# A change to a kernel

A Trainium2 kernel in Tile for eight cores. Each change is traced through the code before it is run; then its result is given, and at the end why.

## The inputs

From the reference program:

~~~python
kernel_name = 'mk_macaron_d1_jaxref_r4_ffece8'
~~~

The reference program's inputs, by name, type and shape, before any split over the cores:

~~~text
L0_attn_x: bfloat16 [1, 4096, 256]
L0_attn_w_in_local: bfloat16 [768, 256]
L0_attn_b_in_local: bfloat16 [768]
L0_attn_w_out_local: bfloat16 [256, 256]
L0_attn_b_out_local: bfloat16 [256]
L0_attn_w_in_global: bfloat16 [768, 256]
L0_attn_b_in_global: bfloat16 [768]
L0_attn_w_out_global: bfloat16 [256, 256]
L0_attn_b_out_global: bfloat16 [256]
L0_ffn_gate_weight: bfloat16 [32, 256]
L0_ffn_e_score_correction_bias: bfloat16 [32]
L0_ffn_experts_gate_up: bfloat16 [32, 256, 256]
L0_ffn_experts_down: bfloat16 [32, 256, 128]
L0_ffn_shared_gate_w: bfloat16 [256, 256]
L0_ffn_shared_up_w: bfloat16 [256, 256]
L0_ffn_shared_down_w: bfloat16 [256, 256]
~~~

## The kernel

This version passes the check below.

~~~python
from concourse import mybir, library_config
import concourse.bass as bass
from concourse.masks import make_identity
BF = mybir.dt.bfloat16
F16 = mybir.dt.float16
F32 = mybir.dt.float32
ALU = mybir.AluOpType
ACTF = mybir.ActivationFunctionType
AXX = mybir.AxisListType.X
PE = mybir.EngineType.PE
POOL = mybir.EngineType.Pool
ACTE = mybir.EngineType.Activation
DVE = mybir.EngineType.DVE
AX = ("core_a", "core_b", "hbm")
GROUP = [list(range(8))]
NEG = -3.0e38
BIG = 1.0e30
NP = 17
def input_shard_spec():
    return {"L0_attn_x": (None, AX, None)}
class K:
    pass
class Norm:
    def __init__(self, k, x):
        self.k, self.x = k, x
        self.hi = k.wk.tile([128, 2, 256], F16, name="ln_hi", tag="ln_hi", bufs=3)
        self.st = k.wk.tile([128, 2, 6], F32, name="ln_st", bufs=3)
        self.mv = k.wk.tile([128, 2, 2], F32, name="ln_mv", bufs=3)
        self.rs = k.wk.tile([128, 2, 2], F32, name="ln_rs", bufs=3)
    def stat(self, t):
        self.k.nc.vector.bn_stats(self.st[:, t, :], self.x[:, t, :])
    def scale(self, lo=0, hi=2):
        nc, mv = self.k.nc, self.mv
        for t in range(lo, hi):
            nc.vector.bn_aggr(mv[:, t, :], self.st[:, t, :])
        nc.vector.tensor_scalar(mv[:, lo:hi, 1:2], mv[:, lo:hi, 1:2], 1e-5, None, ALU.add)
        nc.gpsimd.tensor_tensor(self.rs[:, lo:hi, 0:1], mv[:, lo:hi, 1:2], self.k.mhalf[:, lo:hi].unsqueeze(2), ALU.pow)
    def apply(self, t):
        self.k.nc.vector.tensor_scalar(self.hi[:, t, :], self.x[:, t, :], self.mv[:, t, 0:1], self.rs[:, t, 0:1],
                                       ALU.subtract, ALU.mult)
    def apply_act(self, t):
        self.k.nc.scalar.activation(self.hi[:, t, :], self.x[:, t, :], ACTF.Identity, bias=self.rs[:, t, 1:2], scale=self.rs[:, t, 0:1])
    def neg(self):
        self.k.nc.vector.scalar_tensor_tensor(self.rs[:, :, 1:2], self.mv[:, :, 0:1], -1.0, self.rs[:, :, 0:1], ALU.mult, ALU.mult)
    def shift(self, apply=False):
        if apply:
            for t in range(2):
                self.apply_act(t)
                yield
        self.full = []
        for t in range(2):
            f = self.k.wk.tile([128, 256], F32, name="ln_full", bufs=4)
            self.k.nc.scalar.activation(f[:], self.x[:, t, :], ACTF.Identity, bias=self.rs[:, t, 1:2], scale=self.rs[:, t, 0:1])
            self.full.append(f)
            yield
    def wide(self):
        self.full = []
        for t in range(2):
            f = self.k.wk.tile([128, 256], F32, name="ln_full", bufs=4)
            self.k.nc.vector.tensor_scalar(f[:], self.x[:, t, :], self.mv[:, t, 0:1], self.rs[:, t, 0:1], ALU.subtract, ALU.mult)
            self.full.append(f)
    def low(self, eng=None):
        self.lo = self.k.wk.tile([128, 2, 256], F16, name="ln_lo", bufs=2)
        for t in range(2):
            (eng or self.k.nc.vector).tensor_sub(self.lo[:, t, :], self.full[t][:], self.hi[:, t, :])
            yield
    def gen(self, stats=True):
        if stats:
            for t in range(2):
                self.stat(t)
                yield
        self.scale()
        yield
        yield
        for t in range(2):
            self.apply(t)
            yield
    def run(self):
        for _ in self.gen():
            pass
        return self.hi
def drain(g):
    for _ in g:
        pass
def to_T(k, src, name, bufs=2, act=False, tag="a"):
    nc = k.nc
    dst = k.wk.tile([128, 2, 256], F16, name=name, bufs=bufs)
    ps = k.ps.tile([128, 2, 256], F16, name="ps_t", tag=tag, bufs=3)
    for t in range(2):
        for c in range(2):
            nc.tensor.transpose(ps[:, c, t * 128:(t + 1) * 128], src[:, t, c * 128:(c + 1) * 128], k.ident[:])
    (nc.scalar.copy if act else nc.vector.tensor_copy)(dst[:], ps[:])
    return dst
def router(k, hiT, lo, name):
    nc, wk = k.nc, k.wk
    v = nc.vector
    loT = to_T(k, lo, "loT", act=True)
    yield
    lg = k.ps.tile([128, 2, 32], F32, name="ps_lg", tag="a", bufs=3)
    for t in range(2):
        n = 0
        for src in (hiT, loT):
            for c in range(2):
                nc.tensor.matmul(lg[:, t, :], src[:, c, t * 128:(t + 1) * 128], k.gw[:, c, :], start=(n == 0), stop=(n == 3))
                n += 1
    th = wk.tile([128, 2, 32], F32, name="r_th", bufs=2)
    nc.scalar.activation(th[:], lg[:], ACTF.Tanh, scale=0.5)
    s = wk.tile([128, 2, 32], F32, name="r_s", bufs=2)
    nc.scalar.activation(s[:], th[:], ACTF.Copy, bias=0.5, scale=0.5)
    yield
    f = wk.tile([128, 2, 32], F32, name="r_f", bufs=2)
    v.scalar_tensor_tensor(f[:], th[:], 0.5, k.rb[:], ALU.mult, ALU.add)
    yield
    f4 = f[:].rearrange("p t (g j) -> p t g j", j=4)
    gm = wk.tile([128, 2, 8], F32, name="r_gm", bufs=2)
    v.tensor_reduce(gm[:], f4, AXX, ALU.max)
    yield
    g8 = wk.tile([128, 2, 8], F32, name="r_g8", bufs=2)
    for t in range(2):
        v.max(g8[:, t, :], gm[:, t, :])
    yield
    v.memset(g8[:, :, 4:8], NEG)
    yield
    g2 = wk.tile([128, 2, 8], F32, name="r_g2", bufs=2)
    for t in range(2):
        v.match_replace(g2[:, t, :], g8[:, t, :], gm[:, t, :], BIG)
    yield
    fm = wk.tile([128, 2, 32], F32, name="r_fm", bufs=2)
    v.scalar_tensor_tensor(fm[:].rearrange("p t (g j) -> p t g j", j=4), g2[:].unsqueeze(3).to_broadcast([128, 2, 8, 4]),
                           0.1 * BIG, f4, ALU.is_ge, ALU.mult)
    yield
    t8 = wk.tile([128, 2, 8], F32, name="r_t8", bufs=2)
    for t in range(2):
        v.max(t8[:, t, :], fm[:, t, :])
    yield
    v.memset(t8[:, :, 6:8], NEG)
    yield
    f2 = wk.tile([128, 2, 32], F32, name="r_f2", bufs=2)
    for t in range(2):
        v.match_replace(f2[:, t, :], t8[:, t, :], fm[:, t, :], BIG)
    yield
    tw = wk.tile([128, 2, 32], F32, name="r_tw", bufs=2)
    v.scalar_tensor_tensor(tw[:], f2[:], 0.1 * BIG, s[:], ALU.is_ge, ALU.mult)
    yield
    sm = wk.tile([128, 2], F32, name="r_sm", bufs=2)
    v.tensor_reduce(sm[:], tw[:], AXX, ALU.add)
    yield
    v.tensor_scalar(sm[:], sm[:], 1e-20, None, ALU.add)
    yield
    v.reciprocal(sm[:], sm[:])
    yield
    c = wk.tile([128, 2, 32], F16, name="r_c", bufs=2)
    v.scalar_tensor_tensor(c[:], tw[:], 2.5, sm[:].unsqueeze(2).to_broadcast([128, 2, 32]), ALU.mult, ALU.mult)
    k.c[name] = c
def weights_row(k, c, name):
    nc, wk = k.nc, k.wk
    ps = k.ps.tile([32, 256], F16, name="ps_c", tag="a", bufs=3)
    for t in range(2):
        nc.tensor.transpose(ps[:, t * 128:(t + 1) * 128], c[:, t, :], k.ident[:])
    cT = wk.tile([32, 256], F16, name="r_cT", bufs=2)
    nc.vector.tensor_copy(cT[:], ps[:])
    row = wk.tile([1, 32 * 256], F16, name="r_row", bufs=1)
    k.rowq.dma_start(out=row[:].rearrange("o (e t) -> o e t", e=32), in_=cT[:])
    k.row[name] = row
def spread(k, name, lo, hi):
    cb = k.cb.setdefault(name, [])
    for n in range(lo, hi):
        t = k.wk.tile([128, 4, 256], F16, name="f_cb", bufs=10)
        k.nc.gpsimd.partition_broadcast(t[:], k.row[name][0:1, n * 1024:(n + 1) * 1024])
        cb.append(t)
def warm(k, n):
    p = k.ps.tile([128, 256], F32, name="ps_warm", tag="y", bufs=1)
    for _ in range(n):
        k.nc.tensor.matmul(p[:], k.ident[:], k.fill[:], start=True, stop=True)
def tick(k, n, jobs=None):
    jobs = k.jobs if jobs is None else jobs
    while jobs and n:
        try:
            next(jobs[0])
            n -= 1
        except StopIteration:
            jobs.pop(0)
class Half:
    def __init__(self, k, name):
        self.k, self.name, self.m = k, name, {}
        self.y = None
    def gu(self, p, hiT, ahead, tags):
        k = self.k
        nc = k.nc
        g, u = (k.ps.tile([128, 2, 256], F32, name=f"ps_{n}{tag}", tag=tag, bufs=(3 if tag == "g" else 1)) for n, tag in zip("gu", tags))
        for o, r in ((g, 0), (u, 1)):
            for i in range(2):
                for c in range(2):
                    if p == 0:
                        w = (k.sg if r == 0 else k.su)[:, c, i * 128:(i + 1) * 128]
                    else:
                        b = (2 * p - 2 + i) * 256 + r * 128
                        w = k.gT[:, c, b:b + 128]
                    nc.tensor.matmul(o[:, i, :], w, hiT[:, c, :], start=(c == 0), stop=(c == 1))
        ahead()
        sg = k.wk.tile([128, 2, 256], F16, name="f_sg", bufs=3)
        nc.scalar.activation(sg[:], g[:], ACTF.Silu)
        tick(k, 1, k.ajobs)
        m = k.wk.tile([128, 2, 256], F16, name="f_m", bufs=22)
        nc.vector.tensor_tensor(m[:], u[:], sg[:], ALU.mult)
        tick(k, 3)
        self.m[p] = m
    def scale(self, p):
        k = self.k
        if p == 0:
            return self.m[p]
        h = self.m[p]
        e = 2 * p - 2
        k.nc.vector.tensor_tensor(h[:], h[:], k.cb[self.name][e // 4][:, e % 4:e % 4 + 2, :], ALU.mult)
        tick(k, 1)
        return h
    def down(self, ps):
        k = self.k
        if self.y is None:
            self.y = [k.ps.tile([128, 256], F32, name=f"ps_y{t}", tag="yo"[t], bufs=1) for t in range(2)]
        hs = {p: self.m[p] for p in ps}
        for t in range(2):
            for p in ps:
                for i in range(2):
                    w = k.sd[:, i, :] if p == 0 else k.dT[:, (2 * p - 2 + i) * 256:(2 * p - 1 + i) * 256]
                    k.nc.tensor.matmul(self.y[t][:], hs[p][:, i, t * 128:(t + 1) * 128], w,
                                       start=(p == 0 and i == 0), stop=(p == NP - 1 and i == 1))
    def residual(self, x, dt, name, ts=(0, 1)):
        if ts[0] == 0:
            self.r = self.k.sb.tile([128, 2, 256], dt, name=name)
        r = self.r
        for t in ts:
            self.k.nc.vector.scalar_tensor_tensor(r[:, t, :], self.y[t][:], 0.5, x[:, t, :], ALU.mult, ALU.add)
        return r
def moe(k, hiT, events, names, s0=17, s1=18):
    H = [Half(k, names[0]), Half(k, names[1])]
    end = 2 * NP - 1
    plan = {s0: [0]}
    nxt = 1
    for n in range(s1, end):
        cap = nxt + 4 if nxt < NP else min(NP + n - 23, end - 7)
        plan[n] = []
        while nxt < (min(cap, NP) if nxt < NP else cap):
            plan[n].append(nxt)
            nxt += 1
    plan[end] = list(range(nxt, end + 1))
    order = list(range(2 * NP))
    for n in range(2 * NP):
        def ahead():
            must = max(plan.get(n + 1, []) + plan.get(n, []) + [-1])
            c = 0
            while order and order[0] < n and (order[0] <= must or (n > 22 and c < 1)):
                q = order.pop(0)
                H[q // NP].scale(q % NP)
                c += 1
        H[n // NP].gu(n % NP, hiT[n // NP], ahead, ["gggyo"[j % 5] for j in (2 * n, 2 * n + 1)] if n < s0 else "gg")
        if n == 2 * NP - 1:
            H[1].scale(NP - 1)
        for ev in events.get(n, ()):
            ev(H)
        for h in range(2):
            ps = [q % NP for q in plan.get(n, []) if q // NP == h]
            if ps:
                H[h].down(ps)
    return H
class Local:
    def __init__(self, k, xT, tag):
        self.k, self.xT, self.tag = k, xT, tag
        self.qk, self.av, self.PT, self.S, self.mx = ([None] * 4 for _ in range(5))
    def bank(self, shape, dt, name, tag="a"):
        return self.k.ps.tile(shape, dt, name=name, tag=tag, bufs=3)
    def proj(self, ms, dve=(), tag="a"):
        k, nc = self.k, self.k.nc
        for m in ms:
            p = self.bank([128, 256], F32, "ps_qk", tag)
            for c in range(2):
                nc.tensor.matmul(p[:], k.wil[:, c, m * 128:(m + 1) * 128], self.xT[:, c, :], start=(c == 0), stop=(c == 1))
            o = k.wk.tile([128, 256], F16, name=f"a_qk{m}", bufs=2)
            if m in dve:
                nc.vector.tensor_scalar(o[:], p[:], k.bl[:, m:m + 1], None, ALU.add)
            else:
                nc.scalar.activation(o[:], p[:], ACTF.Identity, bias=k.bl[:, m:m + 1])
            self.qk[m] = o
    def values(self):
        k, nc = self.k, self.k.nc
        p = self.bank([128, 2, 256], F32, "ps_v")
        for t in range(2):
            for c in range(2):
                nc.tensor.matmul(p[:, t, :], self.xT[:, c, t * 128:(t + 1) * 128], k.wil[:, c, 512:768], start=(c == 0), stop=(c == 1))
        self.v = k.v1[self.tag]
        nc.scalar.copy(self.v[:, :, :, 0:32], p[:].rearrange("p t (a d) -> p t a d", d=32))
    def each(self, r, f):
        ro = slice(32 * r, 32 * r + 32)
        for t in range(2):
            for j in range(2):
                for i in range(2):
                    tok = slice(t * 128 + 64 * i, t * 128 + 64 * i + 64)
                    f(slice(64 * i, 64 * i + 64), 2 * t + j, self.qk[j][ro, tok], self.qk[2 + j][ro, tok])
    def scores(self, *rs):
        k, nc = self.k, self.k.nc
        for r in rs:
            S = self.bank([128, 4, 64], F32, "ps_S")
            self.each(r, lambda sl, n, a, b: nc.tensor.matmul(S[sl, n, :], a, b, start=True, stop=True, skip_group_check=True))
            self.S[r] = S
    def top(self, *rs):
        k, nc = self.k, self.k.nc
        for r in rs:
            self.mx[r] = k.wk.tile([128, 4], BF, name="a_mx", bufs=8)
            nc.vector.tensor_reduce(self.mx[r][:], self.S[r][:], AXX, ALU.max, negate=True)
    def turned(self, *rs):
        k, nc = self.k, self.k.nc
        for r in rs:
            S = self.bank([128, 4, 64], F32, "ps_ST")
            self.each(r, lambda sl, n, a, b: nc.tensor.matmul(S[sl, n, :], b, a, start=(n == 0), stop=False, skip_group_check=True))
            for n in range(4):
                for i in range(2):
                    sl = slice(64 * i, 64 * i + 64)
                    nc.tensor.matmul(S[sl, n, :], self.mx[r][sl, n:n + 1].to_broadcast([64, 64]), k.ident[sl, sl],
                                     start=False, stop=(n == 3), skip_group_check=True)
            self.S[r] = S
    def probs(self, *rs):
        k, nc = self.k, self.k.nc
        for r in rs:
            e = k.wk.tile([128, 4, 64], F16, name="a_PT", bufs=8)
            nc.scalar.activation(e[:], self.S[r][:], ACTF.Exp, scale=32 ** -0.5)
            self.PT[r] = e
    def mix(self, t):
        k, nc = self.k, self.k.nc
        if t == 0:
            self.ao = k.wk.tile([128, 2, 256], F16, name="a_o", bufs=2)
        b = self.bank([128, 8, 33], F32, "ps_av")
        for r in range(4):
            for j in range(2):
                a = 4 * j + r
                for i in range(2):
                    sl = slice(64 * i, 64 * i + 64)
                    nc.tensor.matmul(b[sl, a, :], self.PT[r][sl, 2 * t + j, :], self.v[sl, t, a, :],
                                     start=True, stop=True, skip_group_check=True)
        self.av[t] = b
    def norm(self, t):
        k, nc = self.k, self.k.nc
        b = self.av[t]
        rc = k.wk.tile([128, 8, 1], F32, name="a_rc", bufs=2)
        nc.vector.reciprocal(rc[:], b[:, :, 32:33])
        nc.vector.tensor_tensor(self.ao[:, t, :].rearrange("p (a d) -> p a d", d=32), b[:, :, 0:32],
                                rc[:].to_broadcast([128, 8, 32]), ALU.mult)
    def turn(self):
        self.aoT = to_T(self.k, self.ao, "a_oT", act=True)
    def out(self):
        k, nc = self.k, self.k.nc
        self.o = self.bank([128, 2, 256], F32, "ps_o")
        for t in range(2):
            for j in range(2):
                nc.tensor.matmul(self.o[:, t, :], self.aoT[:, j, t * 128:(t + 1) * 128], k.wol[:, j, :],
                                 start=(t == 0 and j == 0), stop=False, skip_group_check=True)
    def globals(self, half, g):
        k, nc = self.k, self.k.nc
        for t in range(2):
            tt = 2 * half + t
            nc.tensor.matmul(self.o[:, t, :], k.ind2[:, tt * 128:(tt + 1) * 128], g[:], start=False, stop=True, skip_group_check=True)
    def finish(self, x1, norm, other=None):
        k, nc = self.k, self.k.nc
        for t in range(2):
            nc.vector.tensor_add(norm.x[:, t, :], self.o[:, t, :], x1[:, t, :])
            yield
            norm.stat(t)
            yield
            norm.scale(t, t + 1)
            yield
            if other and t == 0:
                other.top(3)
def segment_means(k, hi, half):
    nc = k.nc
    p = k.ps.tile([128, 2, 2, 2], F32, name="ps_gm", tag="a", bufs=3)
    for t in range(2):
        for c in range(2):
            nc.tensor.matmul(p[:, c, t, :], hi[:, t, c * 128:(c + 1) * 128], k.ind[:], start=True, stop=True, skip_group_check=True)
    nc.vector.tensor_copy(k.mine[:].rearrange("p (c s) -> p c s", c=2)[:, :, 4 * half:4 * half + 4],
                          p[:].rearrange("p c t s -> p c (t s)"))
def global_attention(k):
    nc, sb, wk = k.nc, k.sb, k.wk
    def bank(shape, dt, name):
        return k.ps.tile(shape, dt, name=name, tag="g", bufs=3)
    m2 = k.mine[:].rearrange("p (c s) -> p c s", c=2)
    mT = sb.tile([128, 2, 64], F16, name="g_mT")
    nc.vector.tensor_copy(mT[:].rearrange("p c (r s) -> p c r s", r=8), k.every[:].rearrange("p r (c s) -> p c r s", c=2))
    pk = bank([128, 2, 72], F32, "ps_gk")
    for m in range(2):
        for c in range(2):
            nc.tensor.matmul(pk[:, m, 0:8], k.wig[:, c, m * 128:(m + 1) * 128], m2[:, c, :], start=(c == 0), stop=(c == 1))
    for m in range(2):
        for c in range(2):
            nc.tensor.matmul(pk[:, m, 8:72], k.wig[:, c, 256 + m * 128:256 + (m + 1) * 128], mT[:, c, :], start=(c == 0), stop=(c == 1))
    yield
    for m in range(2):
        nc.vector.tensor_scalar(k.gq[:, m, 0:8], pk[:, m, 0:8], k.bg[:, m:m + 1], 0.125, ALU.add, ALU.mult)
    kk = sb.tile([128, 2, 64], F16, name="g_k")
    nc.vector.tensor_tensor(kk[:], pk[:, :, 8:72], k.bg[:, 2:4].unsqueeze(2).to_broadcast([128, 2, 64]), ALU.add)
    S = bank([128, 64], F32, "ps_gS")
    for a in range(4):
        m, sl = a // 2, slice(64 * (a % 2), 64 * (a % 2) + 64)
        nc.tensor.matmul(S[32 * a:32 * a + 32, :], k.gq[sl, m, :], kk[sl, m, :], start=True, stop=True, skip_group_check=True)
    yield
    mx = wk.tile([128, 1], F32, name="g_mx")
    nc.vector.tensor_reduce(mx[:], S[:], AXX, ALU.max, negate=True)
    pv = bank([64, 256], F32, "ps_gv")
    for c in range(2):
        nc.tensor.matmul(pv[:], mT[:, c, :], k.wig[:, c, 512:768], start=(c == 0), stop=(c == 1))
    e = wk.tile([128, 64], F32, name="g_e")
    sm = wk.tile([128, 1], F32, name="g_sm")
    nc.scalar.activation(e[:], S[:], ACTF.Exp, bias=mx[:], accum_out=sm[:])
    yield
    rc = wk.tile([128, 1], F32, name="g_rc")
    nc.vector.reciprocal(rc[:], sm[:])
    e2 = wk.tile([128, 64], F16, name="g_e2")
    nc.vector.tensor_scalar(e2[:], e[:], rc[:], None, ALU.mult)
    pp = bank([64, 128], F16, "ps_gP")
    nc.tensor.transpose(pp[:], e2[:], k.ident[:])
    v = sb.tile([64, 256], F16, name="g_v")
    nc.scalar.copy(v[:], pv[:])
    yield
    PT = wk.tile([64, 128], F16, name="g_PT")
    nc.vector.tensor_copy(PT[:], pp[:])
    po = bank([128, 2, 8], F32, "ps_go")
    for a in range(4):
        nc.tensor.matmul(po[64 * (a % 2):64 * (a % 2) + 64, a // 2, :], v[:, a * 64:a * 64 + 64], PT[:, 32 * a:32 * a + 8],
                         start=True, stop=True, skip_group_check=True)
    yield
    o = wk.tile([128, 2, 8], F16, name="g_o")
    nc.vector.tensor_copy(o[:], po[:])
    pg = bank([8, 256], F32, "ps_gg")
    for m in range(2):
        nc.tensor.matmul(pg[:], o[:, m, :], k.wog[:, m, :], start=(m == 0), stop=(m == 1))
    yield
    g = wk.tile([8, 256], F16, name="g_g")
    nc.vector.tensor_add(g[:], pg[:], k.bo[:])
    k.g = g
def kernel(tc, ins, outs):
    nc = tc.nc
    k = K()
    k.nc, k.tc = nc, tc
    k.row, k.cb, k.c = {}, {}, {}
    k.jobs, k.ajobs = [], []
    out = outs[0]
    I = {n[3:]: a for n, a in ins.items()}
    with tc.sbuf_pool(name="cst", bufs=1) as cst, tc.sbuf_pool(name="sb", bufs=1) as k.sb, \
            tc.sbuf_pool(name="wk", bufs=1) as k.wk, tc.psum_pool(name="ps", bufs=1) as k.ps, \
            tc.manual_schedule(engines={PE, POOL, ACTE, DVE}):
        x0 = []
        for h in range(2):
            t = cst.tile([128, 2, 256], BF, name=f"x0{h}")
            (nc.sync, nc.scalar)[h].dma_start(out=t[:], in_=I["attn_x"][0, h * 256:(h + 1) * 256, :].rearrange("(t p) h -> p t h", p=128))
            x0.append(t)
        nc.scalar.preload_act_table_set("silu_and_others")
        k.ident = cst.tile([128, 128], F16, name="ident")
        make_identity(nc, k.ident[:])
        k.fill = cst.tile([128, 256], F16, name="fill")
        nc.vector.memset(k.fill[:], 0.0)
        k.mhalf = cst.tile([128, 2], F32, name="mhalf")
        nc.gpsimd.memset(k.mhalf[:], -0.5)
        rbb = cst.tile([128, 32], BF, name="rbb")
        nc.scalar.dma_start(out=rbb[:], in_=I["ffn_e_score_correction_bias"][:].partition_broadcast(128))
        def wT(name, ap, rows, cols):
            t = cst.tile([128, cols // 128, rows], BF, name=name)
            nc.sync.dma_start_transpose(out=t[:], in_=ap)
            return t
        k.sg = wT("sgw", I["ffn_shared_gate_w"][:], 256, 256)
        k.su = wT("suw", I["ffn_shared_up_w"][:], 256, 256)
        k.gT = cst.tile([128, 2, 32 * 256], BF, name="gT")
        k.dT = cst.tile([128, 32 * 256], BF, name="dT")
        gf = I["ffn_experts_gate_up"][:].rearrange("e r h -> (e r) h")
        df = I["ffn_experts_down"][:].rearrange("e h i -> (e h) i")
        def load(kind, e0, n):
            a, b = e0 * 256, (e0 + n) * 256
            if kind == "g":
                nc.sync.dma_start_transpose(out=k.gT[:, :, a:b], in_=gf[a:b, :])
            else:
                nc.sync.dma_start_transpose(out=k.dT[:, a:b].unsqueeze(1), in_=df[a:b, :])
        load("g", 0, 2)
        load("g", 2, 2)
        k.gw = wT("gw", I["ffn_gate_weight"][:], 32, 256)
        for e0 in range(4, 32, 4):
            load("g", e0, 4)
        k.sd = wT("sdw", I["ffn_shared_down_w"][:], 256, 256)
        for e0 in range(0, 32, 8):
            load("d", e0, 8)
        k.wil = wT("wil", I["attn_w_in_local"][:], 768, 256)
        k.wol = wT("wol", I["attn_w_out_local"][:], 256, 256)
        k.wig = wT("wig", I["attn_w_in_global"][:], 768, 256)
        k.wog = wT("wog", I["attn_w_out_global"][:], 256, 256)
        k.gq = cst.tile([128, 2, 32], F16, name="g_q")
        k.v1 = {h: cst.tile([128, 2, 8, 33], F16, name=f"v1{h}") for h in "oy"}
        k.ind2 = cst.tile([8, 512], F16, name="ind2")
        k.ind = cst.tile([128, 2], F16, name="ind")
        k.rb = cst.tile([128, 2, 32], F32, name="rb")
        k.mine = k.sb.tile([128, 16], F16, name="g_mine")
        k.every = k.sb.tile([128, 8, 16], F16, name="g_every")
        nc.gpsimd.memset(k.ind2[:], 1.0)
        nc.gpsimd.affine_select(out=k.ind2[:], in_=k.ind2[:], compare_op=ALU.is_ge, fill=0.0, base=0, pattern=[[1, 512]], channel_multiplier=-64)
        nc.gpsimd.affine_select(out=k.ind2[:], in_=k.ind2[:], compare_op=ALU.is_ge, fill=0.0, base=63, pattern=[[-1, 512]], channel_multiplier=64)
        N = {"a": Norm(k, x0[0]), "b": Norm(k, x0[1])}
        N["a"].run()
        warm(k, 18)
        hiT = [to_T(k, N["a"].hi, "hiT"), None]
        N["a"].neg()
        drain(N["a"].shift())
        N["b"].run()
        N["b"].neg()
        nc.gpsimd.load_library(library_config.all_libraries[10])
        nc.gpsimd.memset(k.gq[:], 0.0)
        for h in "oy":
            nc.gpsimd.memset(k.v1[h][:, :, :, 32:33], 1.0)
        nc.gpsimd.memset(k.ind[:], 0.0)
        for i in range(2):
            nc.gpsimd.memset(k.ind[64 * i:64 * i + 64, i:i + 1], 1.0 / 64)
        blb = cst.tile([128, 2, 6], BF, name="blb")
        for n, nm in enumerate(("attn_b_in_local", "attn_b_in_global")):
            nc.sync.dma_start(out=blb[:, n, :], in_=I[nm][:].rearrange("(m p) -> p m", p=128))
        bob = cst.tile([8, 2, 256], BF, name="bo2")
        nc.sync.dma_start(out=bob[:, 0, :], in_=I["attn_b_out_local"][:].partition_broadcast(8))
        nc.sync.dma_start(out=bob[:, 1, :], in_=I["attn_b_out_global"][:].partition_broadcast(8))
        def biases():
            blf = cst.tile([128, 2, 6], F32, name="blf")
            nc.vector.tensor_copy(blf[:], blb[:])
            k.bl, k.bg = blf[:, 0, :], blf[:, 1, :]
            k.bo = cst.tile([8, 256], F32, name="bo")
            k.vb = cst.tile([128, 2, 2, 8], BF, name="vb")
            nc.vector.tensor_copy(k.vb[:], blb[:, :, 4:6].unsqueeze(3).to_broadcast([128, 2, 2, 8]))
            nc.vector.tensor_add(k.bo[:], bob[:, 0, :], bob[:, 1, :])
        def out_bias(H):
            p = k.ps.tile([8, 256], F32, name="ps_vb", tag="a", bufs=3)
            for n, w in enumerate((k.wol, k.wog)):
                for j in range(2):
                    nc.tensor.matmul(p[:], k.vb[:, n, j, :], w[:, j, :], start=(n == 0 and j == 0), stop=(n == 1 and j == 1))
            nc.vector.tensor_add(k.bo[:], k.bo[:], p[:])
        ctx = {}
        def begin(h, name, nm):
            def f(H):
                ctx[name] = router(k, ctx["hiT"][h], N[nm].lo, name)
                next(ctx[name])
            return f
        def logits(name):
            def f(H):
                next(ctx[name])
                k.jobs.append(ctx[name])
            return f
        def end(name, n=8):
            def f(H):
                while ctx[name] in k.jobs:
                    tick(k, 1)
                weights_row(k, k.c[name], name)
                spread(k, name, 0, n)
            return f
        def bg(make):
            return lambda H: k.jobs.append(make())
        k.rowq = nc.gpsimd
        ctx["hiT"] = hiT
        drain(N["a"].low())
        def bshift(H):
            k.ajobs.append(N["b"].shift())
        def first(H):
            nc.vector.tensor_scalar(k.rb[:], rbb[:].unsqueeze(1).to_broadcast([128, 2, 32]), 0.5, None, ALU.add)
            begin(0, "1A", "a")(H)
        def lowB(H):
            while k.ajobs:
                tick(k, 1, k.ajobs)
            drain(N["b"].low(nc.gpsimd))
        def TB(H):
            hiT[1] = to_T(k, N["b"].hi, "hiT")
        x1 = [None, None]
        xT = [None, None]
        loc = [None, None]
        def x1A(H):
            x1[0] = H[0].residual(x0[0], F32, "x1A")
            N["c"] = Norm(k, x1[0])
            k.jobs.append(N["c"].gen())
        def a1(H):
            while k.jobs:
                tick(k, 1)
            biases()
            xT[0] = to_T(k, N["c"].hi, "xT", act=True)
            segment_means(k, N["c"].hi, 0)
            loc[0] = Local(k, xT[0], "o")
        def P(*ms):
            return lambda H: loc[0].proj(ms)
        def S(r):
            def f(H):
                loc[0].scores(r)
                loc[0].top(r)
            return f
        def rest(H):
            spread(k, "1B", 4, 8)
        ev = {2: [first], 4: [logits("1A"), bshift], 11: [lowB], 12: [end("1A")], 14: [TB], 15: [begin(1, "1B", "b")], 16: [logits("1B")],
              21: [end("1B", 4)], 22: [x1A], 26: [a1, rest], 27: [P(0, 2)], 28: [P(1, 3), lambda H: loc[0].values()],
              29: [S(0), out_bias], 30: [S(1)], 31: [S(2)], 32: [S(3)]}
        H = moe(k, hiT, ev, ("1A", "1B"))
        nc.scalar.preload_act_table_set("natural_log_exp_and_others")
        A = loc[0]
        for r in range(4):
            A.turned(r)
            A.probs(r)
        for t in range(2):
            x1[1] = H[1].residual(x0[1], F32, "x1B", (t,))
            if t == 0:
                N["d"] = Norm(k, x1[1])
            N["d"].stat(t)
            N["d"].scale(t, t + 1)
        N["d"].apply(0)
        N["d"].apply(1)
        warm(k, 5)
        segment_means(k, N["d"].hi, 1)
        with tc.collective(replica_groups=GROUP, shared_outs=[k.every[:]], sems=1) as cc:
            (recv,) = cc.sems
            cc.remote_dma_broadcast_einops(k.every[:], k.mine[:], remote_sem=recv, repeat="R p f -> S p R f")
            cc.wait_inc(recv, 16, acquire=[k.every[:]])
        xT[1] = to_T(k, N["d"].hi, "xT", act=True)
        A.mix(0)
        A.mix(1)
        A.norm(0)
        B = loc[1] = Local(k, xT[1], "y")
        B.proj([0, 2], (2,))
        B.proj([1, 3], (3,), "g")
        A.norm(1)
        B.values()
        B.scores(0, 1)
        ga = global_attention(k)
        next(ga)
        B.top(0, 1)
        A.turn()
        B.scores(2)
        warm(k, 3)
        next(ga)
        next(ga)
        B.top(2)
        B.turned(0)
        B.probs(0)
        warm(k, 4)
        next(ga)
        A.out()
        next(ga)
        B.scores(3)
        next(ga)
        x2 = [k.sb.tile([128, 2, 256], F32, name=f"x2{h}") for h in range(2)]
        N["e"], N["f"] = Norm(k, x2[0]), Norm(k, x2[1])
        warm(k, 5)
        drain(ga)
        A.globals(0, k.g)
        drain(A.finish(x1[0], N["e"], B))
        B.turned(1)
        B.probs(1)
        warm(k, 4)
        B.turned(2, 3)
        B.probs(2, 3)
        nc.scalar.preload_act_table_set("silu_and_others")
        B.mix(0)
        B.mix(1)
        ps = k.ps.tile([128, 2, 256], F16, name="ps_t", tag="g", bufs=3)
        hiT2 = [k.wk.tile([128, 2, 256], F16, name="hiT", bufs=2), None]
        for t in range(2):
            N["e"].apply(t)
            for c in range(2):
                nc.tensor.transpose(ps[:, c, t * 128:(t + 1) * 128], N["e"].hi[:, t, c * 128:(c + 1) * 128], k.ident[:])
            warm(k, 4)
            (nc.scalar.copy, nc.vector.tensor_copy)[t](hiT2[0][:, :, t * 128:(t + 1) * 128], ps[:, :, t * 128:(t + 1) * 128])
        N["e"].neg()
        drain(N["e"].shift())
        drain(N["e"].low(nc.gpsimd))
        B.norm(0)
        B.norm(1)
        k.rowq = nc.sync
        ctx["hiT"] = hiT2
        every = [k.sb.tile([128, 8, 2, 256], BF, name="every0")]
        final = [k.sb.tile([128, 8, 256], BF, name=f"final{t}") for t in range(2)]
        def store(h, t, src, engs):
            o = out[0].rearrange("(r x) h -> x r h", r=8)[h * 256 + t * 128:h * 256 + t * 128 + 128]
            w = 8 // len(engs)
            for n, e in enumerate(engs):
                e.dma_start(out=o[:, n * w:(n + 1) * w, :], in_=src[:, n * w:(n + 1) * w, :])
        def spread_rows(cc, sem, dst, src):
            cc.remote_dma_broadcast_einops(dst, src, remote_sem=sem, repeat="R p f -> S p R f")
        def x3A(H):
            x3 = H[0].residual(x2[0], BF, "x3A")
            with tc.collective(replica_groups=GROUP, shared_outs=[every[0][:]], sems=1) as cc:
                spread_rows(cc, cc.sems[0], every[0][:].rearrange("p r t h -> p r (t h)"), x3[:].rearrange("p t h -> p (t h)"))
                cc.wait_inc(cc.sems[0], 16, acquire=[every[0][:]])
            for t in range(2):
                store(0, t, every[0][:, :, t, :], [nc.sync])
        def last(Hb):
            with tc.collective(replica_groups=GROUP, shared_outs=[e[:] for e in final], sems=2) as cc:
                for t in range(2):
                    x3 = Hb.residual(x2[1], BF, "x3B", (t,))
                    spread_rows(cc, cc.sems[t], final[t][:], x3[:, t, :])
                for t in range(2):
                    cc.wait_inc(cc.sems[t], 16, acquire=[final[t][:]])
            for t in range(2):
                store(1, t, final[t][:], [nc.sync, nc.scalar])
        def rowsB(H):
            B.out()
            B.globals(1, k.g)
        def normB(H):
            ctx["f"] = B.finish(x1[1], N["f"])
            k.jobs.append(ctx["f"])
        def TB2(H):
            hiT2[1] = to_T(k, N["f"].hi, "hiT")
        def lowF(H):
            while k.ajobs:
                tick(k, 1, k.ajobs)
            drain(N["f"].low(nc.gpsimd))
        def fshift(H):
            while ctx["f"] in k.jobs:
                tick(k, 1)
            N["f"].neg()
            k.ajobs.append(N["f"].shift(True))
        ev = {0: [lambda H: B.turn()], 1: [begin(0, "2A", "e")], 2: [rowsB, normB], 3: [logits("2A")], 6: [fshift], 11: [TB2], 13: [lowF], 14: [end("2A")],
              15: [begin(1, "2B", "f")], 16: [logits("2B")], 21: [end("2B")], 22: [x3A]}
        H = moe(k, hiT2, ev, ("2A", "2B"))
        last(H[1])
~~~

## The check

Each version is built for the chip and then run in the instruction-level simulator with its race detector on. The run must end, and the outputs must be finite and agree with the reference within bounds. A version can fail by a data race, a semaphore race, a deadlock, NaN or inf, wrong values, a read of memory that it has not written, or a refusal by the build. The simulator fills memory that was never written with NaN and refuses most reads of bytes that still belong to an earlier tile. Tile gives a tile its slot at its first write; tiles of one tag take their slots in the order in which the code first writes them, while other ready work may be reordered; a deadlock over slots is found when the kernel is built.

## Change 1, to the kernel above

~~~diff
--- before.py
+++ after.py
@@ -451,36 +451,38 @@
             t = cst.tile([128, 2, 256], BF, name=f"x0{h}")
             (nc.sync, nc.scalar)[h].dma_start(out=t[:], in_=I["attn_x"][0, h * 256:(h + 1) * 256, :].rearrange("(t p) h -> p t h", p=128))
             x0.append(t)
-        nc.scalar.preload_act_table_set("silu_and_others")
         k.ident = cst.tile([128, 128], F16, name="ident")
         make_identity(nc, k.ident[:])
         k.fill = cst.tile([128, 256], F16, name="fill")
         nc.vector.memset(k.fill[:], 0.0)
         k.mhalf = cst.tile([128, 2], F32, name="mhalf")
         nc.gpsimd.memset(k.mhalf[:], -0.5)
-        rbb = cst.tile([128, 32], BF, name="rbb")
-        nc.scalar.dma_start(out=rbb[:], in_=I["ffn_e_score_correction_bias"][:].partition_broadcast(128))
-        def wT(name, ap, rows, cols):
+        def wT(name, ap, rows, cols, eng=nc.sync):
             t = cst.tile([128, cols // 128, rows], BF, name=name)
-            nc.sync.dma_start_transpose(out=t[:], in_=ap)
+            eng.dma_start_transpose(out=t[:], in_=ap)
             return t
         k.sg = wT("sgw", I["ffn_shared_gate_w"][:], 256, 256)
-        k.su = wT("suw", I["ffn_shared_up_w"][:], 256, 256)
+        k.su = wT("suw", I["ffn_shared_up_w"][:], 256, 256, nc.scalar)
         k.gT = cst.tile([128, 2, 32 * 256], BF, name="gT")
         k.dT = cst.tile([128, 32 * 256], BF, name="dT")
         gf = I["ffn_experts_gate_up"][:].rearrange("e r h -> (e r) h")
         df = I["ffn_experts_down"][:].rearrange("e h i -> (e h) i")
-        def load(kind, e0, n):
+        def load(kind, e0, n, eng=nc.sync):
             a, b = e0 * 256, (e0 + n) * 256
             if kind == "g":
-                nc.sync.dma_start_transpose(out=k.gT[:, :, a:b], in_=gf[a:b, :])
+                eng.dma_start_transpose(out=k.gT[:, :, a:b], in_=gf[a:b, :])
             else:
-                nc.sync.dma_start_transpose(out=k.dT[:, a:b].unsqueeze(1), in_=df[a:b, :])
+                eng.dma_start_transpose(out=k.dT[:, a:b].unsqueeze(1), in_=df[a:b, :])
         load("g", 0, 2)
-        load("g", 2, 2)
-        k.gw = wT("gw", I["ffn_gate_weight"][:], 32, 256)
-        for e0 in range(4, 32, 4):
+        load("g", 2, 2, nc.scalar)
+        load("g", 4, 2)
+        k.gw = wT("gw", I["ffn_gate_weight"][:], 32, 256, nc.scalar)
+        load("g", 6, 2, nc.scalar)
+        nc.scalar.preload_act_table_set("silu_and_others")
+        for e0 in range(8, 32, 4):
             load("g", e0, 4)
+        rbb = cst.tile([128, 32], BF, name="rbb")
+        nc.scalar.dma_start(out=rbb[:], in_=I["ffn_e_score_correction_bias"][:].partition_broadcast(128))
         k.sd = wT("sdw", I["ffn_shared_down_w"][:], 256, 256)
         for e0 in range(0, 32, 8):
             load("d", e0, 8)
@@ -607,7 +609,6 @@
             N["d"].scale(t, t + 1)
         N["d"].apply(0)
         N["d"].apply(1)
-        warm(k, 5)
         segment_means(k, N["d"].hi, 1)
         with tc.collective(replica_groups=GROUP, shared_outs=[k.every[:]], sems=1) as cc:
             (recv,) = cc.sems
@@ -628,13 +629,11 @@
         B.top(0, 1)
         A.turn()
         B.scores(2)
-        warm(k, 3)
         next(ga)
         next(ga)
         B.top(2)
         B.turned(0)
         B.probs(0)
-        warm(k, 4)
         next(ga)
         A.out()
         next(ga)
@@ -642,13 +641,11 @@
         next(ga)
         x2 = [k.sb.tile([128, 2, 256], F32, name=f"x2{h}") for h in range(2)]
         N["e"], N["f"] = Norm(k, x2[0]), Norm(k, x2[1])
-        warm(k, 5)
         drain(ga)
         A.globals(0, k.g)
         drain(A.finish(x1[0], N["e"], B))
         B.turned(1)
         B.probs(1)
-        warm(k, 4)
         B.turned(2, 3)
         B.probs(2, 3)
         nc.scalar.preload_act_table_set("silu_and_others")
@@ -660,8 +657,7 @@
             N["e"].apply(t)
             for c in range(2):
                 nc.tensor.transpose(ps[:, c, t * 128:(t + 1) * 128], N["e"].hi[:, t, c * 128:(c + 1) * 128], k.ident[:])
-            warm(k, 4)
-            (nc.scalar.copy, nc.vector.tensor_copy)[t](hiT2[0][:, :, t * 128:(t + 1) * 128], ps[:, :, t * 128:(t + 1) * 128])
+                (nc.scalar.copy, nc.vector.tensor_copy)[t](hiT2[0][:, :, t * 128:(t + 1) * 128], ps[:, :, t * 128:(t + 1) * 128])
         N["e"].neg()
         drain(N["e"].shift())
         drain(N["e"].low(nc.gpsimd))
~~~

### Trace

1. The diff in order.
 - Load hunk: the Silu table preload and the `rbb` DMA move later. `wT` and `load` gain `eng`; `suw`, `gw`, experts 2-3 and 6-7 go to `nc.scalar`. The group of experts 4-7 is split in two, and the sync loop starts at 8.
 - Five hunk places drop a `warm` call between the two `moe` calls (5, 3, 4, 5 and 4 matmuls on tag "y").
 - Last hunk: `warm(k, 4)` is dropped, and the copy from `ps` (tag "g", 3 slots) into `hiT2[0]` is indented four more spaces.

2. Coverage of `gT`. The calls are (0,2), (2,2), (4,2), (6,2), then e0 = 8, 12, 16, 20, 24, 28 with n = 4. The columns are 0:512, 512:1024, 1024:1536, 1536:2048, then 2048:3072 up to 7168:8192. All 8192 columns are written once. In `gu`, p = 1 reads from b = 0, p = 8 from (14)*256 = 3584, and p = 16 ends at 31*256 + 256 = 8192. Every block has a writer under the same tile.

3. Do transposes on two streams corrupt each other? The Trainium skill, on the DMA page, says that transposes in flight from SP and ACT together can silently corrupt both destinations and that the later stream must wait for the full count of the earlier. Here `sgw` is on sync and `suw` on scalar, with nothing written by hand between them. Tile, however, serializes transposing DMAs on different descriptor streams, and the kernel is in Tile with these calls outside any critical section. In program order they are sgw, suw, g0, g2, g4, gw, g6, g8, and the waits follow the order in which Tile schedules them. Both ACT and SP issue their own parts in that same order, so the edges all point forward and no cycle forms.

4. Are the operands legal on the ACT queue? The plain DMA transpose is HWDGE only, and ACT is one of the two HWDGE issuers. The data are BF, two bytes. The row counts are 256, 512 and 32, multiples of 16. The destination is SBUF. This place closes.

5. Is anything read before its moved writer? `rbb` is now allocated and loaded after the gate/up weights. Its only reader is in `first`, run from `ev[2]`, far below in program order, and the read gets the DMA's semaphore from Tile. `preload_act_table_set` still precedes the first Silu; the ACT work before it is only DMA issue. `k.gw` is first read in `router` at `logits`, after its load. These close.

6. Removed `warm` calls. Each allocates `ps_warm` on tag "y" with bufs=1, writes it with matmuls and nobody reads it. Does a later use of tag "y" rely on one? After the first `moe`, `H[0].y[0]` and `H[1].y[0]` held tag "y" and their last reads are in `residual`; the next first write to "y" comes in the second `moe`, through the list "gggyo" in `gu`. The release of the earlier tile depends on its readers, not on a warm tile in between. The calls also carry no semaphore of their own. With fewer tiles in the rotation, the slot order for "y" only gets shorter, so nothing here hangs.

7. The last hunk. The lines now read:
 `for c in range(2):`
 `nc.tensor.transpose(ps[:, c, t * 128:(t + 1) * 128], ...)`
 `(nc.scalar.copy, nc.vector.tensor_copy)[t](hiT2[0][:, :, t * 128:(t + 1) * 128], ps[:, :, t * 128:(t + 1) * 128])`
 The copy sits at the transpose's indentation, so it is in the body of the `c` loop and runs four times rather than twice.

8. First trip, t = 0, c = 0. The transpose writes `ps[:, 0, 0:128]`, bytes 0 to 255 of each partition. The scalar copy then reads `ps[:, :, 0:128]`, which is bytes 0 to 255 and also `ps[:, 1, 0:128]`, bytes 512 to 767. Who has written bytes 512 to 767 under this `ps`? Its tile() call stands just above the loop, and the first write to it is the transpose just counted; the `c = 1` transpose stands after the copy. No other line names this tile, so the answer is nobody.

9. Does reordering rescue the read? PE and ACT are under `tc.manual_schedule`, and in any case Tile sees the `c = 1` transpose as a write after the copy's read of the same bytes, so it holds the transpose until the copy finishes. The dependency fixes the wrong order rather than repairing it.

10. What is in those bytes? Tag "g" has three slots. Since the second half of the first `moe`, the tag has carried the `ps_qk` tiles of `B.proj([1, 3], (3,), "g")` and six tiles of `global_attention`, and before them full-bank `gu` tiles. So the bytes hold an earlier tile's data. The values would be overwritten by the second copy at c = 1, which covers both c halves, so the final `hiT2[0]` would be right; only the intermediate read is bad. The check refuses that read by itself, so the later overwrite does not excuse it.

11. Last trips. At t = 1, c = 0, the vector copy reads `ps[:, 1, 128:256]`, bytes 768 to 1023, likewise before its transpose; c = 1 is clean. The same fault stands twice, for certain, on every schedule.

12. Weighing. The two-queue transposes are ordered by Tile, the expert columns are complete, and the warm calls feed nobody. The one fault is the copy inside the `c` loop, which reads half of its source before any write under `ps`. The forecast is a refused read of bytes that still belong to an earlier tile, met at t = 0, c = 0.

Verdict before the run: it reads memory that it has not written, or goes out of bounds (chance of passing: 4 in 100).

### Result

The version read memory that it had not written, or went out of bounds.

~~~text
concourse.bass_interp.WorkerFailure: Worker process crashed during simulation: 1 (exit code 1), 2 (exit code 1), 3 (exit code 1), 4 (exit code 1), 5 (exit code 1), 6 (exit code 1), 7 (exit code 1), 8 (exit code 1)
Worker 1 raised RuntimeError: Attempt to read data for psum tensor ps_t_1573 (id: 125) accessed memory that's potentially conflicting with
- ps_qk_1319 (line 271, id: 105)
- ps_gv_1393 (line 383, id: 113)
~~~

## Trying a fix

Steps 7 to 10 found this fault. The message's reader is `ps_t_1573` (id 125), the tag "g" tile of the last hunk; `ps_qk_1319` (id 105) and `ps_gv_1393` (id 113) are earlier tiles whose bytes the copy at c = 0 meets. The copy has to stand after both transposes.

~~~diff
--- before.py
+++ after.py
@@ -658,5 +658,5 @@
             for c in range(2):
                 nc.tensor.transpose(ps[:, c, t * 128:(t + 1) * 128], N["e"].hi[:, t, c * 128:(c + 1) * 128], k.ident[:])
-                (nc.scalar.copy, nc.vector.tensor_copy)[t](hiT2[0][:, :, t * 128:(t + 1) * 128], ps[:, :, t * 128:(t + 1) * 128])
+            (nc.scalar.copy, nc.vector.tensor_copy)[t](hiT2[0][:, :, t * 128:(t + 1) * 128], ps[:, :, t * 128:(t + 1) * 128])
         N["e"].neg()
         drain(N["e"].shift())
~~~

With the copy back in the body of the `t` loop, both transposes have written every byte of `ps` that it reads, and it runs twice, as in the passing kernel. No tile or slot is added. The remaining risk is a second fault hidden behind the crash: the transposes split over two queues, or the dropped `warm` calls. Tile orders the transposes and nobody reads a warm tile, so the risk weighs little. Chance of passing: 92 in 100.

The patched version passed the check.

The run confirms that moving the copy back to the body of the `t` loop is enough in the simulator; the patched version was not run on a chip. The patch cures the fault and adds no order. It gives up only the copy's new place in the `c` loop. A copy left there but narrowed to slice `c` on both sides would likely serve too, untested. The change's other hunks passed only together.

## Why change 1 failed

The deciding rule comes from the check: most reads of bytes that still belong to an earlier tile are refused, this copy's among them, even when a later write would make the final result right. A new tile on a reused slot owns only what has been written under it. Before the change the copy stood outside the `c` loop, after the `warm(k, 4)` that the change dropped; its place, not the warm-up, protected it.

By the code a chip would not be harmed (not run): the c = 1 copy, on the same engine for that t, rewrites both halves before any consumer reads `hiT2[0]`. Only the checker objects.

The trace in hindsight. The trace's forecast was right. Steps 7 and 8 decided it, and both hold. The patched version keeps the two-queue transposes, the moved `rbb` load and the dropped `warm` calls, so in the simulator the doubts of steps 3, 5 and 6 are settled; the chip is not shown by it.

To carry over. When a change moves a read of a tile, for instance into an inner loop, recount at each trip which bytes of the tile have been written under it, against the bytes that the read covers. A later copy that overwrites the result does not excuse the early read in this check.
